# A change to a kernel

A Trainium2 kernel in Tile. Each change is traced through the code before it is run; then its result is given, and at the end why.

## The inputs

The reference program's inputs, by name, type and shape:

~~~text
L0_attn_x: float32 [1, 2048, 512]
L0_attn_Wx: float32 [512, 512]
L0_attn_Ww: float32 [512, 512]
L0_attn_bw: float32 [512]
L0_attn_Wk: float32 [512, 512]
L0_attn_Wv: float32 [512, 512]
L0_attn_Wr: float32 [512, 512]
L0_attn_Wo: float32 [512, 512]
L0_attn_gamma: float32 [512]
L0_attn_beta: float32 [512]
L0_ffn_gate_w: float32 [12, 512]
L0_ffn_w1: float32 [12, 320, 512]
L0_ffn_w2: float32 [12, 512, 320]
L0_ffn_w3: float32 [12, 320, 512]
~~~

## The kernel

This version passes the check below. Parts that the changes do not touch are left out, as marked.

~~~python
from contextlib import ExitStack, nullcontext
import concourse.bass as bass
import concourse.tile as tile
from concourse import mybir
from concourse.masks import make_identity
from concourse._compat import with_exitstack
FP = mybir.dt.float32
I32 = mybir.dt.int32
AF = mybir.ActivationFunctionType
ALU = mybir.AluOpType
AX = mybir.AxisListType
PSUM = bass.MemoryType.PSUM
PE = mybir.EngineType.PE
COMPUTE = {PE, mybir.EngineType.DVE, mybir.EngineType.Activation}
P = 128
C = 512
KT = C // P
HS = 64
L = 64
T_ALL = 2048
TB = 256
NE = 12
FF = 320
BLK = 4
SOON = 2
EARLY = 2
FIXED = 448
SORTED = [448, 384, 384, 384, 384, 384, 320, 320, 320, 256]
NS = len(SORTED)
LATE = 3
OVB = 36
MAXB = T_ALL // P
NCOL = NE * MAXB + 1
WROW = 4 * 2 * FF + 3 * C
EPS = 1e-5
BLOCKS = [1, 2, 4, 8, 16, 32]
NL = 1 + len(BLOCKS)
PAIRS = L + len(BLOCKS) * L // 2
CST, NCST = [], 0
# ... lines 40 to 43 left out
def tile_kernel(ctx: ExitStack, tc: tile.TileContext, x, WxT, Ww, bw, Wk, Wv, Wr, Wo, gamma, beta, gate_wT, wall, same, masks, rev, cst, empty, ids, out):
    nc = tc.nc
    T = x.shape[0]
    NT = T // P
    NB = T // TB
    NCK = TB // L
    NTB = TB // P
    const = ctx.enter_context(tc.tile_pool(name="const", bufs=1))
    resid = ctx.enter_context(tc.tile_pool(name="resid", bufs=1))
    dr = ctx.enter_context(tc.tile_pool(name="dr", bufs=1, space=bass.MemoryType.DRAM))
    xs = resid.tile([P, NT, C], FP, tag="xs", name="xs")
    def load_x(i0, n):
        nc.sync.dma_start(xs[:, i0 : i0 + n, :], x[i0 * P : (i0 + n) * P, :].rearrange("(n p) d -> p n d", p=P))
    ident = const.tile([P, P], FP, tag="ident", name="ident")
    make_identity(nc, ident)
    gam = const.tile([P, KT], FP, tag="gam", name="gam")
    bet = const.tile([P, KT], FP, tag="bet", name="bet")
    nbw = const.tile([P, KT], FP, tag="nbw", name="nbw")
    msk = const.tile([P, NL - 1, L // 2], I32, tag="msk", name="msk")
    eye = const.tile([P, L], FP, tag="eye", name="eye")
    gwT = const.tile([P, KT, NE], FP, tag="gwT", name="gwT")
    revs = const.tile([P, NE], FP, tag="revs", name="revs")
    csts = const.tile([P, NCST], FP, tag="csts", name="csts")
    cc = {n: csts[:, lo : lo + w] for n, lo, w in CST}
    pay = const.tile([P, NT, 2, 2], I32, tag="pay", name="pay")
    sums = const.tile([P, NT + 1, NE], FP, tag="sums", name="sums")
    xd = dr.tile([T, C], FP, tag="xd", name="xd")
    acc = dr.tile([T + BLK * P, C], FP, tag="acc", name="acc")
    places = dr.tile([P * NCOL, 2], I32, tag="places", name="places")
    stash = dr.tile([sum(SORTED[-LATE:-1]), C], FP, tag="stash", name="stash")
# ... lines 74 to 85 left out
    mv = const.tile([P, NT, 2], FP, tag="mv", name="mv")
    rstd = const.tile([P, NT], FP, tag="rstd", name="rstd")
    stat = ctx.enter_context(tc.tile_pool(name="stat", bufs=4))
    def stats(i):
        st = stat.tile([P, 6], FP, tag="st", name="st")
        nc.vector.bn_stats(st, xs[:, i, :])
        nc.vector.bn_aggr(mv[:, i, :], st)
    def root(r, var, n):
        v = stat.tile([P, NT], FP, tag="ve", name="ve")[:, :n]
        t = stat.tile([P, NT], FP, tag="sq", name="sq")[:, :n]
        nc.vector.tensor_scalar_add(v, var, EPS)
        nc.vector.tensor_scalar(t.bitcast(I32), v.bitcast(I32), 1, None, ALU.logical_shift_right)
        nc.vector.tensor_scalar(r.bitcast(I32), t.bitcast(I32), -1.0, float(0x5F375A86), ALU.mult, ALU.add)
        for _ in range(3):
            nc.vector.scalar_tensor_tensor(t, r, -0.5, r, ALU.mult, ALU.mult)
            nc.vector.tensor_mul(t, t, v)
            nc.vector.scalar_tensor_tensor(r, t, 1.5, r, ALU.add, ALU.mult)
    def inv_std(i0, n):
        root(rstd[:, i0 : i0 + n], mv[:, i0 : i0 + n, 1], n)
    def normed(dst, i):
        nc.vector.tensor_scalar(
            dst, xs[:, i, :], mv[:, i, 0:1], rstd[:, i : i + 1], ALU.subtract, ALU.mult
        )
    def load_expert(e):
        w = ewp.tile([P, WROW], FP, tag="w", name="w")
        nc.sync.dma_start(w, wall[e * P : (e + 1) * P, :])
        return w
    with ExitStack() as att:
        aw = att.enter_context(tc.tile_pool(name="aw", bufs=1))
        p2 = att.enter_context(tc.tile_pool(name="p2", bufs=2))
        ps_p = att.enter_context(tc.tile_pool(name="ps_p", bufs=2, space=PSUM))
        ps_a = att.enter_context(tc.tile_pool(name="ps_a", bufs=2, space=PSUM))
        ps_s = att.enter_context(tc.tile_pool(name="ps_s", bufs=1, space=PSUM))
        proj = ctx.enter_context(ExitStack())
        pw = proj.enter_context(tc.tile_pool(name="pw", bufs=1, side="right"))
        wsb = {n: (aw if n == "Wo" else pw).tile([P, KT, C], FP, tag=n, name=n) for n in ("Wa", "Wk", "Wr", "Wv", "Wo")}
        def load_w(queue, to, w):
            queue.dma_start(to, w.rearrange("(k p) n -> p k n", p=P))
        def prepare(b):
            for n in range(NTB):
                stats(b * NTB + n)
            inv_std(b * NTB, NTB)
        def norm(b):
            prepare(b)
            xn = []
            for n in range(NTB):
                t = p2.tile([P, C], FP, tag="xn", name="xn")
                normed(t, b * NTB + n)
                xn.append(t)
            return xn
        taken = []
        def transposed(xn):
            xnT = p2.tile([P, KT, TB], FP, tag="xnT", name="xnT")
            for half in range(KT // 2):
                pool, tag = (ps_p, "psp") if half else (ps_s, "kp")
                ps = pool.tile([P, 2, TB], FP, tag=tag, name="pst")
# ... lines 142 to 158 left out
        def project(w, rhs, take):
            for half in range(KT // 2):
                ps = ps_p.tile([P, 2, TB], FP, tag="psp", name="psp")
# ... lines 162 to 172 left out
        def decays_and_keys(xnT, between=None):
            kT = p2.tile([P, KT, TB], FP, tag="kT", name="kT")
            rT = p2.tile([P, KT, TB], FP, tag="rT", name="rT")
            aT = p2.tile([P, KT, TB], FP, tag="aT", name="aT")
            def take_a(half, ps):
                for j in range(2):
                    m = 2 * half + j
                    nc.scalar.activation(
                        aT[:, m, :], ps[:, j, :], AF.Sigmoid, bias=nbw[:, m : m + 1], scale=-1.0
                    )
            project("Wa", xnT, take_a)
            W = {1: aT.rearrange("p q t -> p (q t)")}
            for B in BLOCKS:
                W[2 * B] = p2.tile([P, KT * TB // (2 * B)], FP, tag=f"W{2 * B}", name=f"W{2 * B}")
# ... lines 187 to 197 left out
        def values(xnT):
            vS = p2.tile([P, NCK, KT, HS], FP, tag="vS", name="vS")
            for n in range(NTB):
                ps = ps_p.tile([P, KT, 2, HS], FP, tag="psp", name="psp")
# ... lines 202 to 214 left out
        def scaled(n, kT, rT, aT, W):
            ts = slice(n * P, (n + 1) * P)
            def decay(B, side):
                w = W[B].rearrange("p (q n) -> p q n", q=KT)[:, :, n * P // B : (n + 1) * P // B]
                w = w.rearrange("p q (i two) -> p q i two", two=2)[:, :, :, side : side + 1]
                return w.to_broadcast([P, KT, P // (2 * B), B])
            qs, ks = {0: rT[:, :, ts]}, {0: kT[:, :, ts], 1: kT[:, :, ts]}
            qs[1] = lvl.tile([P, KT, P], FP, tag="q1", name="q1")
            nc.vector.tensor_mul(qs[1], rT[:, :, ts], aT[:, :, ts])
            for B in BLOCKS:
                q = lvl.tile([P, KT, P], FP, tag=f"q{2 * B}", name=f"q{2 * B}", bufs=3 if 2 * B == L else None)
                k = lvl.tile([P, KT, P], FP, tag=f"k{2 * B}", name=f"k{2 * B}")
# ... lines 227 to 236 left out
        def blocks(ap, B):
            return ap.rearrange("p q (i two b) -> p q i two b", two=2, b=B)
        def levels(n, S, qs, ks, vS, W):
            kp = ps_s.tile([P, 2, KT, HS], FP, tag="kp", name="kp")
# ... lines 241 to 247 left out
            kS = lvl.tile([P, 2, KT, HS], FP, tag="kS", name="kS")
            nc.scalar.copy(kS, kp)
            A = []
            for c in range(2):
                cs = slice(c * L, (c + 1) * L)
                pa = ps_a.tile([P, KT, PAIRS], FP, tag="pa", name="pa")
                for p in range(KT):
                    for l in range(NL):
                        B = BLOCKS[l - 1] if l else 0
# ... lines 257 to 264 left out
                a = lvl.tile([P, KT, L], FP, tag="A", name="A", bufs=4)
# ... lines 266 to 274 left out
            sp = ps_s.tile([P, 2, KT, HS], FP, tag="kp", name="sp")
# ... lines 276 to 283 left out
            for c in range(2):
                new = p2.tile([P, KT, HS], FP, tag="state", name="state", bufs=6)
# ... lines 286 to 290 left out
        def mixed(n, A, states, q, vS):
            yp = ps_s.tile([P, KT, P], FP, tag="yp", name="yp")
            for c in range(2):
                cs = slice(c * L, (c + 1) * L)
                for p in range(KT):
                    for h in range(2):
                        hp = slice(h * HS, (h + 1) * HS)
                        nc.tensor.matmul(yp[hp, p, cs], states[c][hp, p, :], q[hp, p, cs], start=True, stop=False)
                        nc.tensor.matmul(yp[hp, p, cs], vS[hp, 2 * n + c, p, :], A[c][hp, p, :], start=False, stop=True)
            yT = p2.tile([P, KT, P], FP, tag="yT", name="yT")
            nc.scalar.copy(yT, yp)
            return yT
        def residual(i, yT, raw=False):
            ps = ps_p.tile([P, C], FP, tag="psp", name="psp")
            for k in range(KT):
                nc.tensor.matmul(ps, yT[:, k, :], wsb["Wo"][:, k, :], start=(k == 0), stop=(k == KT - 1))
            nc.vector.tensor_add(xs[:, i, :], xs[:, i, :], ps)
            if not raw:
                stats(i)
        laid = []
        class Sorted:
            def __init__(self, i0, n, raw=False):
                self.i0, self.n, self.raw = i0, n, raw
                self.tiles = range(i0, i0 + n)
                if raw:
                    self.transpose()
                    stats(i0)
                inv_std(i0, n)
                for i in self.tiles:
                    normed(xs[:, i, :], i)
                    rows = slice(i * P, (i + 1) * P)
                    nc.sync.dma_start(xd[rows, :], xs[:, i, :])
                    nc.sync.dma_start(acc[rows, :], xs[:, i, :])
            def transpose(self):
                self.xT = []
                for j, i in enumerate(self.tiles):
                    pool, tag = (ps_p, "psp") if j else (ps_s, "kp")
                    ps = pool.tile([P, KT, P], FP, tag=tag, name="pst")
                    for k in range(KT):
                        nc.tensor.transpose(ps[:, k, :], xs[:, i, k * P : (k + 1) * P], ident)
                    xT = rt.tile([P, KT, P], FP, tag="xT", name="xT")
                    nc.scalar.copy(xT, ps)
                    self.xT.append(xT)
            def small(self, tag, *dims):
                return rt.tile([P, *dims], FP, tag=f"{tag}{self.n}", name=tag)
            def score(self):
                n = self.n
                plg = ps_p.tile([P, n, NE], FP, tag="psp", name="lg")
# ... lines 339 to 355 left out
                def wide(ap):
                    return ap.unsqueeze(2).to_broadcast([P, n, NE])
# ... lines 358 to 377 left out
            def place(self):
                n, i0 = self.n, self.i0
                pr = ps_p.tile([P, n, NE], FP, tag="psp", name="pr")
# ... lines 381 to 392 left out
                at = rt.tile([P, 3, 2 * n], I32, tag=f"at{n}", name="at")
# ... lines 394 to 410 left out
        class Soon:
            def __init__(self, i0):
                self.done = ctx.enter_context(ExitStack())
                pool = self.done.enter_context(tc.tile_pool(name="soon", bufs=1, side="right"))
                self.xgT = pool.tile([P, KT, SOON * P], FP, tag="soon_xgT", name="soon_xgT")
                self.h = pool.tile([P, 3, SOON * P], FP, tag="soon_h", name="soon_h")
                self.sg = pool.tile([P, SOON * P], FP, tag="soon_sg", name="soon_sg")
                self.y = pool.tile([P, SOON, C], FP, tag="soon_y", name="soon_y")
                self.pool, self.rows = pool, xd[0 : i0 * P, :]
                self.tab = pool.tile([P, EARLY, SOON, 2], I32, tag="soon_tab", name="soon_tab")
                self.src = pool.tile([P, EARLY, SOON], I32, tag="soon_src", name="soon_src")
                lack = stat.tile([P, NT], FP, tag="ve", name="lack")[:, 0:EARLY]
                self.w = pool.tile([P, WROW], FP, tag="soon_w", name="soon_w")
                nc.sync.dma_start(self.w, wall[0:P, :])
                ps = ps_p.tile([P, NE], FP, tag="psp", name="psl")
# ... lines 426 to 433 left out
            def gather(self, e):
                self.xg = self.pool.tile([P, SOON, C], FP, tag="soon_xg", name="soon_xg")
                for j in range(SOON):
                    nc.gpsimd.indirect_dma_start(
                        self.xg[:, j, :], None, self.rows, bass.IndirectOffsetOnAxis(ap=self.src[:, e, j : j + 1], axis=0)
                    )
            def transpose(self):
                ps = ps_a.tile([P, KT, PAIRS], FP, tag="pa", name="psx")
                for k in range(KT):
                    for j in range(SOON):
                        nc.tensor.transpose(ps[:, k, j * P : (j + 1) * P], self.xg[:, j, k * P : (k + 1) * P], ident)
                half = slice(0, KT // 2), slice(KT // 2, KT)
                nc.scalar.copy(self.xgT[:, half[0], :], ps[:, half[0], :])
                nc.vector.tensor_copy(self.xgT[:, half[1], :], ps[:, half[1], :])
                self.gather(1)
            def product(self, n):
                f, u = n // 2, n % 2
                if not u:
                    self.ps = ps_a.tile([P, KT, PAIRS], FP, tag="pa", name="psg")
# ... lines 453 to 458 left out
                R = FF - 2 * P
# ... lines 460 to 468 left out
            def outputs(self):
                w2 = self.w[:, KT * 2 * FF : WROW].rearrange("p (f d) -> p f d", f=3)
                self.adds = []
                for j in range(SOON):
                    ps = ps_p.tile([P, C], FP, tag="psp", name="pso")
# ... lines 474 to 489 left out
        with ExitStack() as once:
            two = once.enter_context(tc.tile_pool(name="two", bufs=1))
            wxT = two.tile([P, KT, C], FP, tag="wxT", name="wxT")
            ww = two.tile([P, KT, C], FP, tag="ww", name="ww")
# ... lines 494 to 506 left out
            with tc.manual_schedule(engines={PE}):
                ps = [ps_a.tile([P, 2, C], FP, tag="pa", name="psm") for _ in range(KT // 2)]
                ps = [ps[i // 2][:, i % 2, :] for i in range(KT)]
                for k in range(KT):
# ... lines 511 to 514 left out
                    if k == 1:
                        whole = const.tile([P, NE + NS], I32, tag="whole", name="whole")
                        key, whole = whole[:, NE:].bitcast(FP), whole[:, 0:NE]
                        lesser = const.tile([P, NE], FP, tag="lesser", name="lesser")
                        psl = ps_p.tile([P, NE], FP, tag="psp", name="psl")
# ... lines 520 to 526 left out
        lvl = att.enter_context(tc.tile_pool(name="lvl", bufs=2))
        rt = att.enter_context(tc.tile_pool(name="rt", bufs=2))
        state = p2.tile([P, KT, HS], FP, tag="state", name="state", bufs=6)
        nc.vector.memset(state, 0.0)
        with tc.manual_schedule(engines={PE}):
# ... lines 532 to 600 left out
            total = ps_s.tile([P, NE], FP, tag="kp", name="total")
            nc.tensor.matmul(total, cc["ones"], sums[:, NT, :], start=True, stop=True)
            with tc.issue_after(last.placed):
                nc.vector.scalar_tensor_tensor(key, total[:, EARLY:NE], 16.0, revs[:, EARLY:NE], ALU.mult, ALU.add)
                nc.vector.tensor_scalar_add(whole, total, float(P - 1))
            soon.product(4)
            soon.outputs()
    ewp = ctx.enter_context(tc.tile_pool(name="ew", bufs=3))
    tabp = ctx.enter_context(tc.tile_pool(name="tab", bufs=1))
    def small(tag, *dims, dt=FP):
        return tabp.tile([P, *dims], dt, tag=tag, name=tag)
    tab = small("tab", NCOL, 2, dt=I32)
    src = small("src", EARLY * MAXB, dt=I32)
    loaded = nc.sync.dma_start(tab.rearrange("p c w -> p (c w)"), places.rearrange("(p c) w -> p (c w)", p=P))
    which = small("which", NS, NS)
    wix = small("wix", NS, dt=I32)
    with tc.issue_after(last.placed):
        above = small("above", NS, NS)
        order = small("order", NS)
        def over_places(ap):
            return ap.unsqueeze(1).to_broadcast([P, NS, NS])
        def over_experts(ap):
            return ap.unsqueeze(2).to_broadcast([P, NS, NS])
        nc.vector.tensor_tensor(above, over_places(key), over_experts(key), ALU.is_gt)
        nc.vector.tensor_reduce(order, above, AX.X, ALU.add)
        nc.vector.tensor_tensor(which, over_places(order), over_experts(cc["block"][:, 0:NS]), ALU.is_equal)
        nc.vector.tensor_mul(above, which, over_places(cc["first"][:, EARLY:NE]))
        nc.vector.tensor_reduce(order, above, AX.X, ALU.add)
        nc.vector.tensor_scalar(wix, order, 1.0 / MAXB, cc["row"], ALU.mult, ALU.add)
    ids, to, come, share = small("ids", NS, BLK), small("to", NS, BLK, dt=I32), small("come", NS, BLK, dt=I32), small("share", NS, BLK)
    picked, token = small("picked", NS, BLK, NS), small("token", NS, BLK)
    def entries():
        cols = tab[:, EARLY * MAXB : NE * MAXB, :].rearrange("p (e m) w -> p e m w", m=MAXB)[:, :, 0:BLK, :]
        nc.vector.tensor_copy(token, cols[:, :, :, 0])
        for result, part in ((ids, token), (share, cols[:, :, :, 1].bitcast(FP))):
            nc.vector.tensor_mul(
                picked,
                which.unsqueeze(2).to_broadcast([P, NS, BLK, NS]),
                part.rearrange("p e j -> p j e").unsqueeze(1).to_broadcast([P, NS, BLK, NS]),
            )
            nc.vector.tensor_reduce(result, picked, AX.X, ALU.add)
            if result is ids:
                nc.vector.tensor_scalar_min(come, ids, float(T - 1))
                nc.vector.tensor_copy(to, ids)
    def beyond():
        cap, nb, ov, end, step = (small(t, NE) for t in ("cap", "nb", "ov", "end", "step"))
        first, blocks = small("first", NE), small("blocks", NE, dt=I32)
        nc.vector.memset(cap[:, 0:EARLY], float(FIXED))
        nc.vector.tensor_mul(above, which.rearrange("p r e -> p e r"), over_places(cc["caps"]))
        nc.vector.tensor_reduce(cap[:, EARLY:NE], above, AX.X, ALU.add)
        nc.vector.tensor_copy(ov, whole)
        nc.vector.tensor_sub(ov, ov, cap)
        nc.vector.tensor_scalar(ov, ov, float(P - 1), None, ALU.is_gt)
        nc.vector.tensor_scalar(blocks, whole, 7, None, ALU.logical_shift_right)
        nc.vector.tensor_copy(nb, blocks)
        nc.vector.tensor_copy(blocks, cap)
        nc.vector.tensor_scalar(blocks, blocks, 7, None, ALU.logical_shift_right)
        nc.vector.tensor_copy(first, blocks)
        nc.vector.tensor_sub(nb, nb, first)
        nc.vector.tensor_mul(ov, ov, nb)
        nc.vector.tensor_copy(end[:, 0:1], ov[:, 0:1])
        for e in range(1, NE):
            nc.vector.tensor_add(end[:, e : e + 1], end[:, e - 1 : e], ov[:, e : e + 1])
        more = small("more", 2, dt=I32)
        nc.vector.tensor_copy(more[:, 0:1], end[:, NE - 1 : NE])
        nc.vector.tensor_scalar(more[:, 1:2], end[:, NE - 1 : NE], 1.0, None, ALU.min)
        past = small("past", OVB, NE)
        own, beg, at, room, half = (small(t, OVB) for t in ("own", "beg", "at", "room", "half"))
        full, keep = small("full", OVB, dt=I32), small("keep", OVB)
        wrow, prow = small("wrow", OVB, dt=I32), small("prow", OVB, dt=I32)
        ends = end.unsqueeze(1).to_broadcast([P, OVB, NE])
        nc.vector.memset(step, 0.0)
        nc.vector.tensor_sub(step[:, 0 : NE - 1], cap[:, 1:NE], cap[:, 0 : NE - 1])
        nc.vector.tensor_tensor(past, cc["block"].unsqueeze(2).to_broadcast([P, OVB, NE]), ends, ALU.is_ge)
        nc.vector.tensor_reduce(own, past, AX.X, ALU.add)
        weighted = small("weighted", OVB, NE)
        nc.vector.tensor_mul(weighted, past, step.unsqueeze(1).to_broadcast([P, OVB, NE]))
        nc.vector.tensor_reduce(room, weighted, AX.X, ALU.add)
# ... lines 679 to 682 left out
        nc.vector.tensor_scalar(full, full, 7, None, ALU.logical_shift_right)
        nc.vector.tensor_copy(at, full)
        nc.vector.scalar_tensor_tensor(half, at, float(-P), room, ALU.mult, ALU.add)
        nc.vector.tensor_sub(beg, cc["block"], beg)
        nc.vector.tensor_add(at, at, beg)
        nc.vector.scalar_tensor_tensor(at, own, float(MAXB), at, ALU.mult, ALU.add)
        nc.vector.tensor_scalar(at, at, float(NCOL - 1), None, ALU.min)
        nc.vector.tensor_scalar(prow, at, cc["lane"], None, ALU.add)
        nc.vector.tensor_scalar(own, own, float(NE - 1), float(P), ALU.min, ALU.mult)
        nc.vector.tensor_scalar(wrow, own, cc["row"], None, ALU.add)
        nc.vector.tensor_scalar(beg, beg, 0.0, None, ALU.is_equal)
        nc.vector.tensor_scalar(half, half, 1.0, None, ALU.min)
        nc.vector.tensor_mul(half, half, beg)
        nc.vector.tensor_scalar(keep, half, cc["low"], 1.0, ALU.mult, ALU.add)
        return more, wrow, prow, keep
    with ExitStack() as moe:
        xg_ = moe.enter_context(tc.tile_pool(name="xg", bufs=2))
        hp_ = moe.enter_context(tc.tile_pool(name="h", bufs=2))
        sg_ = moe.enter_context(tc.tile_pool(name="sg", bufs=3))
        yp_ = moe.enter_context(tc.tile_pool(name="y", bufs=5))
        ps_o = moe.enter_context(tc.tile_pool(name="ps_o", bufs=2, space=PSUM))
        ps_g = moe.enter_context(tc.tile_pool(name="ps_g", bufs=4, space=PSUM))
        ps_x = moe.enter_context(tc.tile_pool(name="ps_x", bufs=2, space=PSUM))
        R = FF - 2 * P
        queue, done = [], []
        def rows(ap, i, n):
            return ap[i * P : (i + n) * P, :].rearrange("(n p) d -> p n d", p=P)
        def gather(cols):
            xg = xg_.tile([P, BLK, C], FP, tag="xg", name="xg")
            for j, (col, n) in enumerate(cols):
                ins = nc.gpsimd.indirect_dma_start(
                    xg[:n, j, :], None, xd[:, :], bass.IndirectOffsetOnAxis(ap=col[:n], axis=0)
                )
                queue[:] = [ins.ins]
            return xg
        def columns(xg, sizes, xgT, ks):
            N = sum(sizes)
            for k in ks:
                ps = ps_x.tile([P, BLK * P], FP, tag="psx", name="psx")
                for j, n in enumerate(sizes):
                    nc.tensor.transpose(
                        ps[:, j * P : j * P + n], xg[:n, j, k * P : (k + 1) * P], ident[:n, :n]
                    )
                copy = nc.vector.tensor_copy if k % 2 else nc.scalar.copy
                copied = copy(xgT[:, k, 0:N], ps[:, 0:N]).ins
                if k % 2:
                    done[:] = [copied]
        def turned():
            return xg_.tile([P, KT, BLK * P], FP, tag="xgT", name="xgT")
        def gathered(xg, sizes):
            xgT = turned()
            columns(xg, sizes, xgT, range(KT))
            return xgT
        def hidden(w, xgT, N, between=None):
            w13 = w[:, 0 : KT * 2 * FF].rearrange("p (k f) -> p k f", k=KT)
            h = hp_.tile([P, 3, BLK * P], FP, tag="h", name="h")
            def product(c0):
                ps = ps_g.tile([P, BLK * P], FP, tag="psg", name="psg")
                for k in range(KT):
                    nc.tensor.matmul(
                        ps[:, 0:N], w13[:, k, c0 : c0 + P], xgT[:, k, 0:N], start=(k == 0), stop=(k == KT - 1)
                    )
                return ps
            for f in range(3):
                if f < 2:
                    g, u, n = product(2 * f * P)[:, 0:N], product((2 * f + 1) * P)[:, 0:N], P
                else:
                    ps = product(4 * P)
                    g, u, n = ps[0:R, 0:N], ps[R : 2 * R, 0:N], R
                sg = sg_.tile([P, BLK * P], FP, tag="sg", name="sg")
                nc.scalar.activation(sg[:n, 0:N], g, AF.Sigmoid)
                with tc.issue_after(begun[0]) if begun else nullcontext():
                    nc.vector.tensor_mul(sg[:n, 0:N], sg[:n, 0:N], g)
                    done[:] = [nc.vector.tensor_mul(h[:n, f, 0:N], sg[:n, 0:N], u).ins]
                if between is not None:
                    between(f)
            return h
        SYNC = mybir.DependencyInfo(mybir.DependencyClass.Sync, mybir.DependencyReason.DATA)
        earlier = list(soon.adds)
        def products(w, h, cols, together=False):
            w2 = w[:, KT * 2 * FF : WROW].rearrange("p (f d) -> p f d", f=3)
            for j0 in range(0, len(cols), 2 if together else 1):
                some = list(enumerate(cols))[j0 : j0 + (2 if together else 1)]
                ps = [ps_o.tile([P, C], FP, tag="pso", name="pso") for _ in some]
                for f in range(3):
                    n = P if f < 2 else R
                    for (j, (_, _, m)), p in zip(some, ps):
                        nc.tensor.matmul(
                            p[:m], h[:n, f, j * P : j * P + m], w2[:n, f, :], start=(f == 0), stop=(f == 2)
                        )
                for (j, (wg, to, m)), p in zip(some, ps):
                    yield j, p[:m], wg[:m], to[:m]
        def weighted(ps, wg):
            m = ps.shape[0]
            y = yp_.tile([P, C], FP, tag="y", name="y")
            nc.scalar.activation(y[:m], ps, AF.Copy, scale=wg)
            return y[:m]
        def at(ap):
            return bass.IndirectOffsetOnAxis(ap=ap, axis=0)
        def apart(ins, before):
            for n, i in enumerate(ins):
                for other in ins[:n]:
                    tc.declare_no_dep(i, other, reason="rows of different tokens")
                for other in before:
                    tc.add_manual_dep(i, other.name, SYNC, reason="rows of the same tokens")
            before[:] = ins
        def outputs(w, h, cols):
            apart(
                [
                    nc.gpsimd.indirect_dma_start(
                        acc[:, :], at(to), weighted(ps, wg), None, compute_op=ALU.add
                    ).ins
                    for _, ps, wg, to in products(w, h, cols)
                ],
                earlier,
            )
        ORDER = mybir.DependencyInfo(mybir.DependencyClass.NoSync, mybir.DependencyReason.DATA)
        mz, rz, less = small("mz", 8, 2), small("rz", 2, 8), small("less", NT)
        nc.vector.memset(mz, 1.0)
        line = []
        def behind(*ins):
            for i in ins:
                for other in line:
                    tc.add_manual_dep(i, other.name, ORDER, reason="issue order")
                line[:] = [i]
        def rows_of(group):
            rows = []
            for ix, m in group.source:
                t = late_.tile([P, C], FP, tag="ga", name="ga", bufs=8)
                ins = nc.gpsimd.indirect_dma_start(t[:m], None, acc[0:T, :], at(ix[:m])).ins
                for other in earlier:
                    tc.add_manual_dep(ins, other.name, SYNC, reason="rows of the same tokens")
                behind(ins)
                rows.append(t)
            return rows
        def stashed(group, y, j):
            row = stash_row(group, j)
            nc.sync.dma_start(stash[row : row + y.shape[0], :], y)
        def fetched(group, j, z):
            n = groups.index(group) - len(groups) + LATE - 1
            m = z.shape[0]
            behind(
                nc.gpsimd.indirect_dma_start(
                    z, None, stash[0 : first_column[n + 1], :], at(near[:m, n, j : j + 1]),
                    bounds_check=first_column[n + 1] - 1, oob_is_err=False, compute_op=ALU.add,
                ).ins
            )
        def joined(z, ps, wg):
            nc.vector.scalar_tensor_tensor(z, ps, wg, z, ALU.mult, ALU.add)
        def late_stats(zs, n0):
            for n, z in enumerate(zs, n0):
                m = z.shape[0]
                st = stat.tile([P, 6], FP, tag="st", name="st")
                nc.vector.bn_stats(st[:m], z)
                nc.vector.bn_aggr(mz[:m, n, :], st[:m])
        def late_roots(n0, n):
            to = slice(n0, n0 + n)
            root(rz[:, 0, to], mz[:, to, 1], n)
            nc.vector.scalar_tensor_tensor(rz[:, 1, to], mz[:, to, 0], -1.0, rz[:, 0, to], ALU.mult, ALU.mult)
        def layernorm(zs, n0, split=False):
            done = []
            for n, z in enumerate(zs, n0):
                m = z.shape[0]
                o = late_.tile([P, C], FP, tag="o", name="o", bufs=6)[:m]
                if split and n % 2:
                    nc.vector.tensor_scalar(o, z, mz[:m, n, 0:1], rz[:m, 0, n : n + 1], ALU.subtract, ALU.mult)
                else:
                    nc.scalar.activation(o, z, AF.Identity, bias=rz[:m, 1, n : n + 1], scale=rz[:m, 0, n : n + 1])
                done.append(o)
            return done
        put = []
        def placed(done, cols):
            for o, to in zip(done, cols):
                ins = nc.gpsimd.indirect_dma_start(
                    out[:, :], at(to[: o.shape[0]]), o, None, bounds_check=T - 1, oob_is_err=False
                ).ins
                for other in put:
                    tc.declare_no_dep(ins, other, reason="rows of different tokens")
                put.append(ins)
                behind(ins)
        def blocks(n):
            return [(j, min(P, n - j * P)) for j in range((n + P - 1) // P)]
        class Group:
            def __init__(self, cols, expert=None, nth=None):
                self.expert, self.nth = expert, nth
                self.sizes = [n for _, n in cols]
                self.N = sum(self.sizes)
                self.source, self.place = [], []
                for j, n in cols:
                    if nth is not None:
                        what = come[:, nth, j : j + 1], share[:, nth, j : j + 1], to[:, nth, j : j + 1]
                    elif j < SOON:
                        entry = soon.tab[:, expert, j, :]
                        what = soon.src[:, expert, j : j + 1], entry[:, 1:2].bitcast(FP), entry[:, 0:1]
                    else:
                        entry, col = tab[:, expert * MAXB + j, :], expert * MAXB + j
                        what = src[:, col : col + 1], entry[:, 1:2].bitcast(FP), entry[:, 0:1]
                    self.source.append((what[0], n))
                    self.place.append((what[1], what[2], n))
        def load_row(ix):
            w = ewp.tile([P, WROW], FP, tag="w", name="w")
            nc.gpsimd.indirect_dma_start(w, None, wall[:, :], bass.IndirectOffsetOnAxis(ap=ix, axis=0))
            return w
        groups = [Group(blocks(FIXED)[:SOON], expert=1), Group(blocks(FIXED)[SOON:], expert=1)]
        groups.append(Group(blocks(FIXED)[SOON:], expert=0))
        groups += [Group(blocks(n), nth=r) for r, n in enumerate(SORTED)]
        weights = {(0, None): soon.w, (1, None): load_expert(1)}
        def load_sorted(r, after=(), kind=SYNC):
            if r < NS:
                weights[None, r] = w = ewp.tile([P, WROW], FP, tag="w", name="w")
                row = nc.values_load(
                    wix[0:1, r : r + 1], engines=(mybir.EngineType.SP,), min_val=0, max_val=(NE - 1) * P
                )
                ins = nc.sync.dma_start(w, wall[bass.ds(row, P), :]).ins
                for other in after:
                    tc.add_manual_dep(ins, other.name, kind, reason="rows that are needed first")
        final = small("final", LATE, BLK, dt=I32)
        near = small("near", LATE - 1, BLK, dt=I32)
        first_column = [sum(g.N for g in groups[len(groups) - LATE : len(groups) - LATE + n]) for n in range(LATE + 1)]
        def stash_row(group, j):
            return first_column[groups.index(group) - len(groups) + LATE] + j * P
        def owners():
            wide = first_column[LATE]
            seen, row, same = small("seen", wide), small("numb", wide), small("same", wide)
            flag, found, none = small("flag", 1), small("found", 1), small("none", 1)
            line_ = small("line", P)
            ps = ps_x.tile([P, BLK * P], FP, tag="psx", name="psi")
            diag = tabp.tile([P, P], FP, tag="diag", name="diag", bufs=2)
            nc.vector.tensor_scalar(diag, ident, cc["row"], None, ALU.mult)
            nc.tensor.matmul(ps[:, 0:P], cc["ones"], diag, start=True, stop=True)
            nc.scalar.copy(line_, ps[:, 0:P])
            for n in range(LATE):
                group, nth = groups[n - LATE], NS - LATE + n
                ps = ps_x.tile([P, BLK * P], FP, tag="psx", name="psi")
                for j, m in enumerate(group.sizes):
                    diag = tabp.tile([P, P], FP, tag="diag", name="diag", bufs=2)
                    nc.vector.tensor_scalar(diag, ident, ids[:, nth, j : j + 1], None, ALU.mult)
                    nc.tensor.matmul(ps[:, j * P : j * P + m], cc["ones"], diag[:, 0:m], start=True, stop=True)
                    c = first_column[n] + j * P
                    nc.vector.tensor_scalar_add(row[:, c : c + m], line_[:, 0:m], float(stash_row(group, j) + 1))
                nc.scalar.copy(seen[:, first_column[n] : first_column[n + 1]], ps[:, 0 : group.N])
            for n in range(LATE):
                lo, hi = first_column[n], first_column[n + 1]
                for j in range(len(groups[n - LATE].sizes)):
                    mine = ids[:, NS - LATE + n, j : j + 1]
                    if n < LATE - 1:
                        nc.vector.tensor_scalar(same[:, hi:wide], seen[:, hi:wide], mine, None, ALU.is_equal)
                        nc.vector.tensor_reduce(flag, same[:, hi:wide], AX.X, ALU.max)
                        nc.vector.scalar_tensor_tensor(
                            final[:, n, j : j + 1], flag, float(2 * T), mine, ALU.mult, ALU.add
                        )
                    else:
                        nc.vector.tensor_copy(final[:, n, j : j + 1], mine)
                    if n:
                        nc.vector.scalar_tensor_tensor(
                            same[:, 0:lo], seen[:, 0:lo], mine, row[:, 0:lo], ALU.is_equal, ALU.mult
                        )
                        nc.vector.tensor_reduce(found, same[:, 0:lo], AX.X, ALU.max)
                        nc.vector.tensor_scalar(none, found, 0.0, float(2 * T), ALU.is_equal, ALU.mult)
                        nc.vector.scalar_tensor_tensor(
                            near[:, n - 1, j : j + 1], found, -1.0, none, ALU.add, ALU.add
                        )
        xgT = gathered(soon.xg, groups[0].sizes)
        with tc.issue_after(done[0]):
            begun = [nc.vector.tensor_scalar_min(src, tab[:, 0 : EARLY * MAXB, 0], float(T - 1)).ins]
        pending = None
        for g, group in enumerate(groups[:-LATE]):
            nxt = gather(groups[g + 1].source)
            if g == 1:
                with tc.issue_after(loaded.ins):
                    load_sorted(0, queue)
                    load_sorted(1, queue)
            w = weights[group.expert, group.nth]
            h = hidden(w, xgT, group.N)
            if g == 0:
                with tc.issue_after(done[0]):
                    entries()
            if g == 2:
                with tc.issue_after(done[0]):
                    more, wrow, prow, keep = beyond()
            if g == 3:
                owners()
            xgT = gathered(nxt, groups[g + 1].sizes)
            if pending is not None:
                outputs(*pending)
            pending = (w, h, group.place)
            if g >= 3:
                load_sorted(g - 1)
        soon.done.close()
        late_ = moe.enter_context(tc.tile_pool(name="late", bufs=1, side="right"))
        a, b, c = groups[-LATE:]
        w_a = weights[None, a.nth]
        def hidden_and_turned(w, xgT, group, xg, ahead):
            to = turned()
            def between(f):
                if f == 1:
                    columns(xg, ahead.sizes, to, range(KT // 2))
            h = hidden(w, xgT, group.N, between)
            columns(xg, ahead.sizes, to, range(KT // 2, KT))
            return h, to
        with tc.manual_schedule(engines=COMPUTE):
# ... lines 984 to 987 left out
            nxt = gather(c.source)
            z_a, z_b, z_c = ([t[:m] for t, m in zip(rows_of(g), g.sizes)] for g in (a, b, c))
            for i in range(0, NT, 2):
                ins = nc.sync.dma_start(xs[:, i : i + 2, :], rows(acc, i, 2)).ins
            load_sorted(NS - 1, [ins], ORDER)
            w_b = weights[None, b.nth]
            h_b, xgT = hidden_and_turned(w_b, xgT, b, nxt, c)
            done_stats = 0
            def tokens(n):
                nonlocal done_stats
                for i in range(done_stats, min(done_stats + n, NT)):
                    stats(i)
                done_stats += n
            tokens(4)
            for j, ps, wg, _ in products(w_a, h_a, a.place):
                y = weighted(ps, wg)
                stashed(a, y, j)
                behind(nc.gpsimd.tensor_add(z_a[j], y, z_a[j]).ins)
            tokens(8)
            late_stats(z_a[:2], 0)
            tokens(2)
            for j, ps, wg, _ in products(w_b, h_b, b.place):
                stashed(b, weighted(ps, wg), j)
                if j == 1:
                    late_stats(z_a[2:], 2)
                    tokens(2)
                if j == 2:
                    inv_std(0, NT)
                    nc.vector.scalar_tensor_tensor(less, mv[:, :, 0], -1.0, rstd, ALU.mult, ALU.mult)
                joined(z_b[j], ps, wg)
                fetched(b, j, z_b[j])
            for j, z in enumerate(z_c):
                fetched(c, j, z)
            def last_norm(i):
                if i % 3 == 2:
                    normed(xs[:, i, :], i)
                else:
                    nc.scalar.activation(
                        xs[:, i, :], xs[:, i, :], AF.Identity, bias=less[:, i : i + 1], scale=rstd[:, i : i + 1]
                    )
                if i % 2:
                    nc.sync.dma_start(rows(out, i - 1, 2), xs[:, i - 1 : i + 1, :])
            def between(f):
                for i in range(6 * f, min(6 * f + 6, NT)):
                    last_norm(i)
            w_c = weights[None, c.nth]
            h_c = hidden(w_c, xgT, c.N, between)
            late_roots(0, len(z_a))
            o = layernorm(z_a, 0)
            n = len(o)
            late_stats(z_b, n)
            late_roots(n, len(z_b))
            for j, ps, wg, _ in products(w_c, h_c, c.place, together=True):
                joined(z_c[j], ps, wg)
                late_stats(z_c[j : j + 1], n + len(z_b) + j)
            o += layernorm(z_b, n)
            n = len(o)
            late_roots(n, len(z_c))
            o += layernorm(z_c, n, split=True)
            late = list(zip(z_a + z_b + z_c, [final[:, g, j : j + 1] for g in range(LATE) for j in range(len(groups[g - LATE].sizes))]))
            placed(o, [col for _, col in late])
        begun.clear()
        n_more = nc.values_load(more[0:1, 0:1], min_val=0, max_val=OVB)
        n_some = nc.values_load(more[0:1, 1:2], min_val=0, max_val=1)
        with tc.For_i(0, n_some, 1):
            for z, col in late:
                nc.gpsimd.indirect_dma_start(
                    acc[:, :], at(col[: z.shape[0]]), z, None, bounds_check=T - 1, oob_is_err=False
                )
        with tc.For_i(0, n_more, 1) as o:
            ix = xg_.tile([P, 3], I32, tag="ix", name="ix")
            entry = xg_.tile([P, 2], I32, tag="entry", name="entry")
            kept = xg_.tile([P, 2], FP, tag="kept", name="kept")
            nc.vector.tensor_copy(ix[:, 0:1], wrow[:, bass.ds(o, 1)])
            nc.vector.tensor_copy(ix[:, 1:2], prow[:, bass.ds(o, 1)])
            nc.vector.tensor_copy(kept[:, 0:1], keep[:, bass.ds(o, 1)])
            nc.gpsimd.indirect_dma_start(entry, None, places[:, :], bass.IndirectOffsetOnAxis(ap=ix[:, 1:2], axis=0))
            nc.vector.tensor_scalar_min(ix[:, 2:3], entry[:, 0:1], float(T - 1))
            nc.vector.tensor_mul(kept[:, 1:2], kept[:, 0:1], entry[:, 1:2].bitcast(FP))
            w = load_row(ix[:, 0:1])
            xgT = gathered(gather([(ix[:, 2:3], P)]), [P])
            for known in (earlier, line, put):
                known.clear()
            block = Group([], expert=1)
            block.source = [(ix[:, 2:3], P)]
            zs = rows_of(block)
            for _, ps, wg, to_ in products(w, hidden(w, xgT, P), [(kept[:, 1:2], entry[:, 0:1], P)]):
                joined(zs[0], ps, wg)
                nc.gpsimd.indirect_dma_start(acc[:, :], at(to_), zs[0], None)
            late_stats(zs, 0)
            late_roots(0, 1)
            placed(layernorm(zs, 0), [entry[:, 0:1]])
def kernel(**inputs):
    import numpy as np
    import concourse.bacc as bacc
    from concourse.bass_utils import run_bass_kernel_spmd
    a = {k: np.asarray(v) for k, v in inputs.items()}
    B, T, D = a["L0_attn_x"].shape
    def columns(v):
        return v.reshape(KT, P).T
    s, t = np.arange(L)[:, None], np.arange(L)[None, :]
    same = np.tile((s == t).astype(np.float32), (2, 1))
    which = [((t // n == s // n + 1) & (s // n % 2 == 0))[:, np.arange(L) // n % 2 == 1] for n in BLOCKS]
    mask = np.tile(np.stack(which, 1).astype(np.int32), (2, 1, 1))
# ... lines 1092 to 1102 left out
    cst = {
        "upper": p < n,
        "ones": np.ones((P, P)),
        "first": np.tile(P * MAXB * np.arange(NE), (P, 1)),
        "block": np.tile(np.arange(OVB), (P, 1)),
# ... lines 1108 to 1111 left out
        "caps": np.tile(SORTED, (P, 1)),
    }
    cst = np.concatenate([cst[c].astype(np.float32) for c, _, _ in CST], axis=1)
    empty = np.zeros((P, NCOL, 2), np.int32)
    empty[:, :, 0] = B * T + p + P * (np.arange(NCOL)[None, :] % MAXB % BLK)
    ids = np.zeros((P, T // P, 2, 2), np.int32)
    ids[:, :, :, 0] = (p + P * np.arange(T // P)[None, :])[:, :, None]
    given = {
        "x": a["L0_attn_x"].reshape(B * T, D),
# ... lines 1121 to 1130 left out
        "rev": np.tile(np.arange(NE, 0, -1, dtype=np.float32), (P, 1)),
        "cst": cst,
        "empty": empty.reshape(P, -1),
        "ids": ids.reshape(P, -1),
    }
    nc = bacc.Bacc("TRN2", target_bir_lowering=False, num_devices=1)
    arrays, args = {}, []
    for n, v in given.items():
        v = np.ascontiguousarray(v)
        arrays[f"in_{n}"] = v
        args.append(nc.dram_tensor(f"in_{n}", v.shape, mybir.dt.from_np(v.dtype), kind="ExternalInput").ap())
    args.append(nc.dram_tensor("out", (B * T, D), FP, kind="ExternalOutput").ap())
    with tile.TileContext(nc) as tc:
        tile_kernel(tc, *args)
    r = run_bass_kernel_spmd(nc, [arrays], core_ids=[0])
    return r.results[0]["out"].reshape(B, T, D)
~~~

## The check

Each version is built for the chip and then run in the instruction-level simulator with its race detector on. The run must end, and the outputs must be finite and agree with the reference within bounds. A version can fail by a data race, a semaphore race, a deadlock, NaN or inf, wrong values, a read of memory that it has not written, or a refusal by the build. The simulator fills memory that was never written with NaN and refuses most reads of bytes that still belong to an earlier tile. Tile gives a tile its slot at its first write; tiles of one tag take their slots in the order in which the code first writes them, while other ready work may be reordered; a deadlock over slots is found when the kernel is built.

## Change 1, to the kernel above

~~~diff
--- before.py
+++ after.py
@@ -661,9 +661,8 @@
         nc.vector.tensor_copy(end[:, 0:1], ov[:, 0:1])
         for e in range(1, NE):
             nc.vector.tensor_add(end[:, e : e + 1], end[:, e - 1 : e], ov[:, e : e + 1])
-        more = small("more", 2, dt=I32)
-        nc.vector.tensor_copy(more[:, 0:1], end[:, NE - 1 : NE])
-        nc.vector.tensor_scalar(more[:, 1:2], end[:, NE - 1 : NE], 1.0, None, ALU.min)
+        more = small("more", 1, dt=I32)
+        nc.vector.tensor_copy(more, end[:, NE - 1 : NE])
         past = small("past", OVB, NE)
         own, beg, at, room, half = (small(t, OVB) for t in ("own", "beg", "at", "room", "half"))
         full, keep = small("full", OVB, dt=I32), small("keep", OVB)
@@ -805,10 +804,10 @@
                 for other in line:
                     tc.add_manual_dep(i, other.name, ORDER, reason="issue order")
                 line[:] = [i]
-        def rows_of(group):
+        def rows_of(group, tag="ga", bufs=8):
             rows = []
             for ix, m in group.source:
-                t = late_.tile([P, C], FP, tag="ga", name="ga", bufs=8)
+                t = late_.tile([P, C], FP, tag=tag, name="ga", bufs=bufs)
                 ins = nc.gpsimd.indirect_dma_start(t[:m], None, acc[0:T, :], at(ix[:m])).ins
                 for other in earlier:
                     tc.add_manual_dep(ins, other.name, SYNC, reason="rows of the same tokens")
@@ -904,6 +903,7 @@
         def owners():
             wide = first_column[LATE]
             seen, row, same = small("seen", wide), small("numb", wide), small("same", wide)
+            nc.vector.tensor_copy(final, ids[:, NS - LATE : NS, :])
             flag, found, none = small("flag", 1), small("found", 1), small("none", 1)
             line_ = small("line", P)
             ps = ps_x.tile([P, BLK * P], FP, tag="psx", name="psi")
@@ -931,8 +931,6 @@
                         nc.vector.scalar_tensor_tensor(
                             final[:, n, j : j + 1], flag, float(2 * T), mine, ALU.mult, ALU.add
                         )
-                    else:
-                        nc.vector.tensor_copy(final[:, n, j : j + 1], mine)
                     if n:
                         nc.vector.scalar_tensor_tensor(
                             same[:, 0:lo], seen[:, 0:lo], mine, row[:, 0:lo], ALU.is_equal, ALU.mult
@@ -1044,20 +1042,14 @@
             n = len(o)
             late_roots(n, len(z_c))
             o += layernorm(z_c, n, split=True)
-            late = list(zip(z_a + z_b + z_c, [final[:, g, j : j + 1] for g in range(LATE) for j in range(len(groups[g - LATE].sizes))]))
-            placed(o, [col for _, col in late])
+            placed(o, [final[:, g, j : j + 1] for g in range(LATE) for j in range(len(groups[g - LATE].sizes))])
         begun.clear()
         n_more = nc.values_load(more[0:1, 0:1], min_val=0, max_val=OVB)
-        n_some = nc.values_load(more[0:1, 1:2], min_val=0, max_val=1)
-        with tc.For_i(0, n_some, 1):
-            for z, col in late:
-                nc.gpsimd.indirect_dma_start(
-                    acc[:, :], at(col[: z.shape[0]]), z, None, bounds_check=T - 1, oob_is_err=False
-                )
         with tc.For_i(0, n_more, 1) as o:
             ix = xg_.tile([P, 3], I32, tag="ix", name="ix")
             entry = xg_.tile([P, 2], I32, tag="entry", name="entry")
-            kept = xg_.tile([P, 2], FP, tag="kept", name="kept")
+            kept = xg_.tile([P, 3], FP, tag="kept", name="kept")
+            ids_ = xg_.tile([P, LATE, BLK], I32, tag="ids_", name="ids_")
             nc.vector.tensor_copy(ix[:, 0:1], wrow[:, bass.ds(o, 1)])
             nc.vector.tensor_copy(ix[:, 1:2], prow[:, bass.ds(o, 1)])
             nc.vector.tensor_copy(kept[:, 0:1], keep[:, bass.ds(o, 1)])
@@ -1070,7 +1062,15 @@
                 known.clear()
             block = Group([], expert=1)
             block.source = [(ix[:, 2:3], P)]
-            zs = rows_of(block)
+            nc.vector.tensor_copy(kept[:, 2:3], cc["block"][:, bass.ds(o, 1)])
+            nc.vector.tensor_scalar(kept[:, 2:3], kept[:, 2:3], float(2 * T), None, ALU.mult)
+            nc.vector.tensor_scalar(ids_, final, kept[:, 2:3], None, ALU.add)
+            for g, zs in enumerate((z_a, z_b, z_c)):
+                for j, z in enumerate(zs):
+                    nc.gpsimd.indirect_dma_start(
+                        acc[:, :], at(ids_[: z.shape[0], g, j : j + 1]), z, None, bounds_check=T - 1, oob_is_err=False
+                    )
+            zs = rows_of(block, "gb", 1)
             for _, ps, wg, to_ in products(w, hidden(w, xgT, P), [(kept[:, 1:2], entry[:, 0:1], P)]):
                 joined(zs[0], ps, wg)
                 nc.gpsimd.indirect_dma_start(acc[:, :], at(to_), zs[0], None)
~~~

### Trace

1. Hunks in order.
- `more` shrinks to `[P, 1]` I32; the clamp column goes.
- `rows_of` gains `tag`, `bufs`; the defaults stay "ga", 8.
- `owners()` gains `tensor_copy(final, ids[:, NS - LATE : NS, :])`, fp32 into I32, shape `[P, 3, 4]`.
- The per-column copy into `final[:, 2, j]` is removed.
- `late` is inlined into `placed`.
- `n_some` and its loop of scatters into `acc` are removed.
- `kept` grows to `[P, 3]`; new tile `ids_`, `[P, 3, 4]` I32, in `xg_`.
- The scatters of `z_a, z_b, z_c` move into the `n_more` loop, indexed by `ids_`; the block's rows use tag "gb", bufs 1, in `late_`.

2. `more`. `tensor_copy(more, end[:, NE - 1 : NE])` is `[P, 1]` to `[P, 1]`. The only reader left is `values_load(more[0:1, 0:1], ...)`. No use of column 1 remains.

3. Does the new copy read unwritten bytes of `ids`? The name `ids` is rebound to `small("ids", NS, BLK)`, `[P, 10, 4]`. `entries()` runs at g == 0 and writes all of it: `tensor_reduce(result, picked, AX.X, ALU.add)` over `[P, NS, BLK, NS]`. Its source `token` is the first four columns of each sorted expert in `tab`, which is loaded whole from `places`. `owners()` runs at g == 3, later in the trace. `ids[:, 7:10, :]` is `[P, 3, 4]`, the shape of `final`, so the read is covered.

4. Values of `final`. The late groups have N = 320, 320, 256, with sizes [128, 128, 64], [128, 128, 64], [128, 128]. For n = 0, 1 and j = 0..2, `scalar_tensor_tensor(final[:, n, j : j + 1], flag, float(2 * T), mine, ...)` overwrites the copy, which stands earlier in the code. For n = 2, j = 0, 1 the copy leaves `ids[:, 9, j]`, which is exactly the old `mine`. Columns [0,3], [1,3], [2,2] and [2,3] were never written before. They are now written, and this matters because step 7 reads `final` whole. The fp32-to-I32 `tensor_copy` runs on VectorE in SBUF with integer values below 2^24. Its neighbours are VectorE ops whose SBUF inputs start at partition 0.

5. Slots of "ga". `z_a, z_b, z_c` hold 3 + 3 + 2 = 8 tiles, filling `bufs=8`. They are now read inside the `n_more` loop, so all 8 stay live through it. A ninth "ga" tile in that body would wait for a release that only comes after the loop. `rows_of(block, "gb", 1)` takes a separate tag, so that cycle does not form. One "gb" tile is used per trip: gathered, `joined`, scattered, normalised. One slot is enough.

6. SBUF growth. "gb" adds 512 × 4 = 2048 B per partition. Before padding, `ids_` adds 48 B × 2 bufs and `kept` 4 B × 2. The sum at this phase, in bytes per partition:
- `xs` 16 × 2048 = 32768.
- `ewp` WROW = 4096 floats, 3 × 16384 = 49152.
- `xg_` "xg" 2 × 8192 plus "xgT" 2 × 8192 = 32768.
- `h` 2 × 6144 = 12288; `sg` 3 × 2048 = 6144; `y` 5 × 2048 = 10240.
- `late_` before the change: 8 × 2048 + 6 × 2048 = 28672.
- `tabp`: `seen`, `numb`, `same` 3 × 3584 = 10752; `tab` 1544; `picked` 1600; `past`, `weighted` 3456; `which`, `above` 800; `diag` 1024; `line` 512; 33 small tiles, near 3500. Together about 23200.
- `const`: `ident` 512, `msk` 768, `eye` 256, `sums` 816, `pay` 256, `gwT` 192, the rest about 500, `csts` about 1300. Together about 4600. `stat` about 600.
The total is about 200,400 B, and 202,600 B after the change. The Trainium skill, page "SBUF — State Buffer", gives about 208 KiB (212,992 B) usable. About 10 KB remain, more than 5 KiB. Lines 40 to 43, 74 to 85 and 1108 to 1111 are left out, so `csts` is not exact. The "soon" pool closes before `late_` opens on the same side.

7. The trip offset. `cc["block"]` holds `np.arange(OVB)`, 36 columns, and `o < n_more <= 36`, so `bass.ds(o, 1)` stays in range.
- o = 0: `kept[:, 2:3]` = 0, `ids_` = `final`.
- o = 1: offset 4096, every index is at least 4096.
- o = 17: offset 69632.
- o = 35: offset 143360, largest index 143360 + 4096 + 2559 = 150015.
All values are below 2^24, so the fp32 add is exact. The pointer scalar is fp32 `[P, 1]` in SBUF, and the stream is I32 in and out on VectorE. `ids_` is fully written before its first read. The largest byte offset, 150015 × 2048, about 307 MB, fits 32 bits.

8. Equivalence with the removed loop. That loop ran once exactly when `end[NE-1] >= 1`, which is when trip 0 exists. On trip 0 the scatters use `final`. Rows flagged with +4096 and filler ids from 2048 up exceed `bounds_check=T - 1` and are dropped under `oob_is_err=False`. Later trips drop everything, so rows updated by an earlier trip are not overwritten with old `z`. Each surviving token has one owner: an earlier group's row is flagged whenever a later group holds the same id. The row slices are `ids_[:128]` or `ids_[:64]`, matching `z.shape[0]`.

9. What ordering left with the removed loop? Its boundary stood between the scatters and the gather `acc[0:T, :]` in `rows_of`. Both now sit in one body. The Trainium skill, page "DMA: Bandwidth & Descriptors", says one queue does not order a DMA that reads what an earlier DMA wrote; a completion wait is required. `acc` is a pool tile of `dr`. The eight scatters declare `acc[:, :]` as written, and the gather reads `acc[0:T, :]`. Tile therefore tracks write-after-write among them and read-after-write into the gather. The new lines make no `declare_no_dep` call: `apart` and `placed` are not applied to them, and `earlier`, `line`, `put` are cleared beforehand. The later scatter of `zs[0]` depends on the gather through the "gb" tile. The back-edge barrier separates trips.

10. Are the `z` tiles final when read? Their last writers (`tensor_add`, `joined`, `fetched`) precede the loop. Nothing in the body writes them, because `zs` is rebound to the "gb" list before `joined(zs[0], ...)`. `layernorm` writes "o" tiles only. The loop names `g`, `j`, `z`, `zs` shadow nothing needed later, and `o` stays the loop index.

11. Weighing. No step reached a fault. The riskiest new access is the gather from `acc` directly after eight scatters in the same body. It is closed by their tracked `acc[:, :]` destination with no waiver. The whole-tile read of `final` is closed by the new `tensor_copy(final, ...)`. The slot cycle is closed by tag "gb". The remaining risk is a build refusal for SBUF, with an estimated 10 KB to spare. The forecast is a pass.

Verdict before the run: it passes the check (chance of passing: 77 in 100).

### Result

The version passed the check.

## Why change 1 passed

A near version deadlocked:

~~~text
DeadlockException: Deadlock detected!
Tile ga_8101 (needed by I-8104, InstDMACopy from kernel.py::811) is waiting for a slot of tag 'ga' (without tag= or offset=, a tile's tag is its name) of pool 'late' (bufs=8); all of that tag's slots are held by ga_7600, ga_7604, ga_7608, ga_7612, ga_7616, ga_7620, ga_7624, ga_7628.
If the tiles on a line above must be live at the same time, raise bufs= for their tag or give some of them another tag.
  line 1144, in kernel: with tile.TileContext(nc) as tc:
~~~

From that version to this one:

~~~diff
--- before.py
+++ after.py
@@ -805,8 +805,8 @@
                     tc.add_manual_dep(i, other.name, ORDER, reason="issue order")
                 line[:] = [i]
-        def rows_of(group):
+        def rows_of(group, tag="ga", bufs=8):
             rows = []
             for ix, m in group.source:
-                t = late_.tile([P, C], FP, tag="ga", name="ga", bufs=8)
+                t = late_.tile([P, C], FP, tag=tag, name="ga", bufs=bufs)
                 ins = nc.gpsimd.indirect_dma_start(t[:m], None, acc[0:T, :], at(ix[:m])).ins
                 for other in earlier:
@@ -904,4 +904,5 @@
             wide = first_column[LATE]
             seen, row, same = small("seen", wide), small("numb", wide), small("same", wide)
+            nc.vector.tensor_copy(final, ids[:, NS - LATE : NS, :])
             flag, found, none = small("flag", 1), small("found", 1), small("none", 1)
             line_ = small("line", P)
@@ -931,6 +932,4 @@
                             final[:, n, j : j + 1], flag, float(2 * T), mine, ALU.mult, ALU.add
                         )
-                    else:
-                        nc.vector.tensor_copy(final[:, n, j : j + 1], mine)
                     if n:
                         nc.vector.scalar_tensor_tensor(
@@ -1072,5 +1071,5 @@
                         acc[:, :], at(ids_[: z.shape[0], g, j : j + 1]), z, None, bounds_check=T - 1, oob_is_err=False
                     )
-            zs = rows_of(block)
+            zs = rows_of(block, "gb", 1)
             for _, ps, wg, to_ in products(w, hidden(w, xgT, P), [(kept[:, 1:2], entry[:, 0:1], P)]):
                 joined(zs[0], ps, wg)
~~~

The tightest place is the slot count of tag "ga" in pool `late`. The late groups have 320, 320 and 256 rows, so `z_a, z_b, z_c` take 3 + 3 + 2 = 8 tiles and fill `bufs=8`. Change 1 moves their scatters into the `n_more` loop (`for g, zs in enumerate((z_a, z_b, z_c))`), so all eight stay live until that loop ends.

The deciding rule comes from the message: tiles that must be live together need more `bufs` or another tag. `zs = rows_of(block, "gb", 1)` gives the block's gather its own tag through the new `tag=tag` and `bufs=bufs` of `rows_of`. A trip needs one such tile.

The near version kept `zs = rows_of(block)`. Its ninth tile, ga_8101, needed by the DMA I-8104, waited for a "ga" slot, while eight tiles, ga_7600 to ga_7628, held them all. In the printed code the name "ga" is given only in `rows_of`, and its calls before the loop make exactly eight tiles, the `z` tiles. The other lines that differ, the copies into `final`, create no "ga" tile and do not bear on this message. Tile found the cycle while building, so no program existed.

The original kernel has the same `rows_of(block)` call. There the last readers of the `z` tiles stood in the earlier `n_some` loop, so their slots were free before the `n_more` loop began.

No run shows the value of `n_more`. The body's values and the order of its `acc` accesses on a chip are not run.

The trace in hindsight. Step 5 decided it: eight live "ga" tiles against `bufs=8`, closed by tag "gb".

Step 7 is false in "largest index 143360 + 4096 + 2559 = 150015". The filler id 2559 stands in column 3, which is never flagged. A flagged filler needs a match in `seen`, whose third blocks hold 64 rows, so it is at most 2048 + 63 + 256 = 2367. The largest value is 149823, still below 2^24.

Step 3 rested on left-out lines that fill `places`. Step 6 rested on estimates for `csts` and the small tiles. The build settles the SBUF doubt. Step 9's ordering is exercised only if the loop ran a trip, which no output shows.

To carry over. When reads of existing tiles move into a `For_i` body, count those tiles as live for the whole loop. Then check that every tile created in the body under the same tag still has a free slot within `bufs`, or has its own tag.
